# A change to a kernel

A Trainium2 kernel in raw Bass. Each change is traced through the code before it is run; then its result is given, and at the end why.

## The inputs

From the reference program:

~~~python
kernel_name = 'mk_conv_attn_hybrid_d2_conv_nhwc768_r4_8cf580'
~~~

The reference program's inputs, by name, type and shape:

~~~text
x: float32 [4, 16, 16, 192]
L0_conv_in_proj_w: float32 [192, 192]
L0_conv_conv_w: float32 [96, 1, 3, 3]
L0_conv_conv_b: float32 [96]
L0_conv_x_proj_w: float32 [4, 44, 96]
L0_conv_dt_projs_w: float32 [4, 96, 12]
L0_conv_dt_projs_b: float32 [4, 96]
L0_conv_A_logs: float32 [384, 16]
L0_conv_Ds: float32 [384]
L0_conv_out_norm_g: float32 [96]
L0_conv_out_norm_b: float32 [96]
L0_conv_out_proj_w: float32 [192, 96]
L1_attn_w_qkv: float32 [576, 192]
L1_attn_b_qkv: float32 [576]
L1_attn_w_proj: float32 [192, 192]
L1_attn_b_proj: float32 [192]
L1_attn_projection: float32 [64, 16]
L1_ffn_Wq: float32 [192, 192]
L1_ffn_bq: float32 [192]
L1_ffn_Wk: float32 [192, 192]
L1_ffn_bk: float32 [192]
L1_ffn_Wv: float32 [192, 192]
L1_ffn_bv: float32 [192]
L1_ffn_Wr: float32 [192, 12]
L1_ffn_br: float32 [12]
L1_ffn_Wo: float32 [192, 192]
L1_ffn_bo: float32 [192]
L1_ffn_ln_g: float32 [192]
L1_ffn_ln_b: float32 [192]
~~~

## The kernel

This version passes the check below. Parts that the changes do not touch are left out, as marked.

~~~python
from contextlib import ExitStack
import concourse.bass as bass
from concourse import mybir
F32 = mybir.dt.float32
BF16 = mybir.dt.bfloat16
ALU = mybir.AluOpType
ACT = mybir.ActivationFunctionType
AX_X = mybir.AxisListType.X
P = 128
IMAGES, SIDE, CH = 4, 16, 192
L = SIDE * SIDE
IMG = 2
WAYS = 2
TOK = WAYS * L
TILES = IMG * L // P
CK = CH // 2
DI, NS, RANK, DIRS = 96, 16, 12, 4
SN = 8
GRP = P // SN
GROUPS = DI // GRP
PARTS = NS // SN
UNITS = PARTS * GROUPS
PER_IMAGE = DIRS // WAYS
XROWS = RANK + 2 * NS
GN_SIZE = CH // 32
HEADS, HD, FEAT, TOPK = 12, 16, 64, 6
HPC = CK // HD
PAIRS = HEADS // 2
KERNEL_EPS = 0.001
PER_ROUND = TOPK // 2
RING = 4
SLOTS = 3
IN_SLOTS = 4
DECAY_SLOTS = 2
STATE_SLOTS = 4
Y_LAG = 3
SOFTPLUS_LINEAR = 40.0
SERIES_BELOW = 0.0025
LAG = 1
PRE_RAW, PRE_CLIP, PRE_EXP, PRE_SERIES, PRE_LN = -4, -3, -2, -1, -1
PRE_MAX, PRE_MAX_SERIES, PRE_INP = 0, 1, 2
FILL_B = (-4, 2)
SECOND_LATER = 3
AT_ROWS, AT_STEP, AT_REPEAT = 0, 3, (7, 13)
LOG_MAX = 82.0
CONST2 = 1 + HPC + TOPK
ONES = 14
BEHIND = (0, 0, 0, 0)
FIRST_STEP = 4
ADD_Y = 3
SCANS = IMAGES * PER_IMAGE
SLOT_COUNT = SCANS * UNITS
FINAL_RING = 8
ATTN_STEPS = (["yT", "yn", "gT", "o", "tn", "tT", "q0", "q1", "q2", "kv00", "kv01", "kv10", "kv11", "cx", "at", "aT",
               "p", "un", "hT", "lg", "cr"])
HEAD_STEPS = ["s0", "t0", "s1", "t1", "w"]
FFN_STEPS = ["wqk", "wv", "fq", "fk", "fv"] + HEAD_STEPS + ["fo", "rn"]
WEIGHT_STEPS = (["w_out", "w_pbd"] + [f"w_qk{i}{rc}{c}" for i in range(2) for rc in range(2) for c in range(2)]
                + ["w_v", "w_proj", "w_f0", "w_f1", "w_f2"])
PE_COST = {"q0": 2.4, "q1": 2.4, "q2": 2.4, "kv00": 2.3, "kv01": 2.3, "kv10": 2.3, "kv11": 2.3, "cx": 3, "at": 3.5, "wqk": 2,
           "wv": 2, "fq": 2.4, "fk": 1.6, "fv": 2, "o": 3, "p": 3, "lg": 4, "s0": 2.5, "s1": 2.5, "t0": 2.5, "t1": 2.5}
PE_COST_ELSE = 1.5
PE_ROOM = 4.0
FRONT_BESIDE = ((0, "conv0", 1), (1, "conv1", 1), (2, "conv2", 1), (3, "z", 0), (4, "silu", 1), (5, "z", 1), (6, "z", 2), (7, "z", 3),
                (9, "conv0", 2), (11, "conv1", 2), (13, "conv2", 2), (15, "silu", 2),
                (17, "conv0", 3), (19, "conv1", 3), (21, "conv2", 3), (23, "silu", 3))
WEIGHTS_AT = (8, 10, 12, 14, 16, 18, 20, 22, 24, 25, 26, 27, 29, 31, 33)
UNITS_AFTER = {step: 1 for step in ("q0", "q1", "q2", "kv00", "kv01", "kv10", "wqk", "wv", "fq", "fk")}
UNITS_AFTER_ELSE = 2
NO_PRODUCT = {"yn", "tn", "un", "rn", "conv0", "conv1", "silu"}
def side_work():
    beside = [[] for _ in range(SLOT_COUNT)]
    for at, step, n in FRONT_BESIDE:
        beside[at].append((step, n))
    for at, step in zip(WEIGHTS_AT, WEIGHT_STEPS):
        beside[at].append((step, 0))
    steps = ATTN_STEPS + FFN_STEPS
    at = {step: i for i, step in enumerate(steps)}
    done = [0] * IMAGES
    def may_go(n):
        if done[n] == len(steps) or n and done[n - 1] < min(len(steps), done[n] + 1 + BEHIND[n]):
            return False
        if n and steps[done[n]] == "s0" and done[n - 1] <= at["w"]:
            return False
        return n < IMG or not (done[n] == at["tT"] and done[n - IMG] <= at["fv"] or done[n] == at["un"] and done[n - IMG] <= at["fo"])
    ready = [PER_IMAGE * UNITS * (n + 1) + FIRST_STEP for n in range(IMAGES)]
    for u in range(PER_IMAGE * UNITS, SLOT_COUNT):
        held = 0.0
        for n in range(IMAGES):
            if ready[n] > u or not may_go(n):
                continue
            step = steps[done[n]]
            if step in HEAD_STEPS and at["yn"] in done or step == "yT" and any(at["s0"] <= d <= at["w"] for d in done):
                continue
            if held and held + PE_COST.get(step, PE_COST_ELSE) > PE_ROOM:
                continue
            held += PE_COST.get(step, PE_COST_ELSE)
            beside[u].append((step, n))
            done[n] += 1
            ready[n] = u + UNITS_AFTER.get(step, UNITS_AFTER_ELSE)
    rest = []
    while min(done) < len(steps):
        for n in range(IMAGES):
            if may_go(n):
                rest.append((steps[done[n]], n))
                done[n] += 1
    return beside, rest
def products(step, n):
    if step in NO_PRODUCT:
        return []
    if step in WEIGHT_STEPS:
        return [step]
    if step == "conv2":
        return [f"conv_{n}"]
    if step in HEAD_STEPS:
        heads = [] if step == "w" else range(int(step[1]), TOPK, 2)
        return {"s": [f"s{n}{j}" for j in heads], "t": [f"pt{n}{j}" for j in heads], "w": [f"pv{n}", f"pd{n}"]}[step[0]]
    return [f"{step}_{n}"]
def preparing(u, at):
    n = (u - at) // UNITS + 1
    if u == max(0, at + SECOND_LATER - (at > PRE_INP)):
        return 1
    return n if (u - at) % UNITS == 0 and 1 < n < SCANS else None
def ring_plan():
    beside, rest = side_work()
    names = ["gm0", "w_in", "gv0", "w_xp", "w_dt", "xh_0", "gm1", "gv1", "w_alog", "w_fold", "xh_1", "xh_2", "xh_3", "d0"]
    for u in range(SLOT_COUNT):
        if preparing(u, PRE_RAW):
            names.append(f"d{preparing(u, PRE_RAW)}")
        for item in beside[u]:
            names += products(*item)
    early = len(names)
    for item in rest:
        names += products(*item)
    plan, held, turn = {}, [0] * FINAL_RING, 0
    for i, name in enumerate(names):
        at = turn % (RING if i < early else FINAL_RING)
        turn = turn + 1 if i + 1 != early else 0
        plan[name] = (i, at, held[at])
        held[at] += 1
    return plan
def hybrid_kernel(nc, x, in_proj_w, conv_w, conv_b, x_proj_w, dt_w, dt_b, A_logs, Ds, norm_g, norm_b, out_proj_w,
                  w_qkv, b_qkv, w_proj, b_proj, projection, Wq, bq, Wk, bk, Wv, bv, Wr, br, Wo, bo, ln_g, ln_b, out):
    ring = ring_plan()
    x_d = x.rearrange("b h w c -> (b h w) c").rearrange("(t p) c -> p t c", p=P)
    out_d = out.rearrange("b h w c -> (b h w) c").rearrange("(t p) c -> p t c", p=P)
    with ExitStack() as ctx:
        ctx.enter_context(nc.allow_non_contiguous_dma(reason="small parameter vectors"))
        def sb(name, shape, dt=F32):
            return ctx.enter_context(nc.sbuf_tensor(name, shape, dt))
        def shared(name, *tenants):
            def words(shape, dt):
                n = 1
                for d in shape[1:]:
                    n *= d
                return n * (2 if dt == BF16 else 4) // 4
            room = sb(name, [P, max(sum(words(*t) for t in tenant) for tenant in tenants)])
            views = []
            for tenant in tenants:
                at = 0
                for shape, dt in tenant:
                    ap = room[0:shape[0], at:at + words(shape, dt)]
                    at += words(shape, dt)
                    if dt == BF16:
                        ap = ap.bitcast(BF16)
                    dims = "abcde"[:len(shape) - 1]
                    if len(dims) > 1:
# ... lines 168 to 171 left out
        def sem(name):
            return ctx.enter_context(nc.semaphore(name))
        step_rows = nc.dram_tensor("step_rows", [2, DI, 2 * TOK], F32, kind="Internal").ap()
        c_rows = nc.dram_tensor("c_rows", [2, PARTS, SN, TOK], F32, kind="Internal").ap()
        b_bc = [ctx.enter_context(nc.psum_tensor(f"b_bc{i}", [P, TOK], F32)) for i in range(PARTS)]
        drv = ctx.enter_context(nc.psum_tensor("drv", [P, TOK], F32))
        y_acc = ctx.enter_context(nc.psum_tensor("y_acc", [P, TOK], F32))
        banks = [ctx.enter_context(nc.psum_tensor(f"ring{i}", [P, TOK], F32)) for i in range(RING)]
        banks += b_bc + [drv, y_acc]
        def bank(name):
            return banks[ring[name][1]]
# ... lines 183 to 197 left out
        neg_half = sb("neg_half", [P, 8])
        a_log = sb("a_log", [P, DIRS * UNITS])
        a_neg = sb("a_neg", [P, DIRS * UNITS])
        outT = sb("outT", [DI, CH])
        dsum = sb("dsum", [DI, 1])
# ... lines 203 to 212 left out
        acc, opw, hn = shared("room_e", [([DI, L], F32), ([CK, 2, DI], F32)], [([P, TILES, CH], F32)])
        inT, dtT, yn, gt, eq = shared("room_f", [([CK, 2, CH], F32), ([RANK, DIRS, DI], F32)],
                                      [([P, TILES, DI], F32), ([1, HEADS, HEADS], F32), ([1, HEADS, HEADS], F32)])
        inw, xpw, dtw, alog, ze, tn = shared("room_h", [([DI, 2, CH], F32), ([XROWS, DIRS, DI], F32), ([DI, DIRS, RANK], F32),
                                                        ([DIRS * UNITS, P], F32)], [([P, 2, DI], F32)],
                                             [([P, TILES, CH], F32)])
        gT = sb("gT", [DI, TOK])
# ... lines 220 to 222 left out
        xpad = xpad.rearrange("p b (y x) -> p b y x", x=SIDE + 2)
        fq = [sb(f"fq{i}", [CK, 2, L]) for i in range(IMG)]
        fk = [sb(f"fk{i}", [CK, L]) for i in range(IMG)]
        fv = [sb(f"fv{i}", [P, 2, TOPK, 2 * HD]) for i in range(IMG)]
        wsv = [sb(f"wsv{i}", [CK + 1, 2, CK]) for i in range(IMG)]
# ... lines 228 to 277 left out
        S = {n: sem("s_" + n) for n in (
# ... lines 279 to 290 left out
        free = [sem(f"s_free{i}") for i in range(FINAL_RING)]
        beside, rest = side_work()
        def fetched(eng, name):
            eng.wait_ge(S["filled"], ring[name][0] + 1)
        def reuse(eng, name):
            _, at, held = ring[name]
            if held:
                eng.wait_ge(free[at], held)
        def taken(eng, name):
            eng.wait_ge(freed(name), ring[name][2] + 1)
        def freed(name):
            return free[ring[name][1]]
        def round_of(n, j):
            return j // 2, n * TOPK + j % 2 * PER_ROUND + j // 2
        def round_before(n, j):
            return (n, j - 1) if j % 2 else (n - 1, j + 1) if n else None
        def gated(eng, n):
            if n:
                taken(eng, f"conv_{n}")
            else:
                eng.wait_ge(S["xs0"], 1)
        def unit(u):
            n, g = u // UNITS, u % UNITS
            return n // PER_IMAGE, n % PER_IMAGE, g // GROUPS, g % GROUPS
        def key_count(n, step):
            return 4 * (n // IMG) + 2 * int(step[2]) + int(step[3]) + 1
        block = ctx.enter_context(nc.Block())
        @block.sync
        def _(sp):
# ... lines 320 to 350 left out
            def keep_c(n):
                taken(sp, f"d{n}")
                sp.dma_start(c_rows[n % 2].rearrange("i s t -> (i s) t"), step2[DI:, 0, :]).then_inc(S["c_kept"], 16)
            def repeat_c(n, i):
                sp.wait_ge(S["c_kept"], 16 * (n + 1))
                if n:
                    sp.wait_ge(S["outp"], UNITS * (n - 1) + GROUPS * (i + 1))
                sp.dma_start(c_rep[:, i, :], c_rows[n % 2, i].unsqueeze(0).to_broadcast([GRP, SN, TOK])).then_inc(S["c_there"][i], 16)
            def keep_step(n):
                sp.wait_ge(S["step"], n + 1)
                if n >= 2:
                    sp.wait_ge(S["decay"], UNITS * (n - 1))
                sp.dma_start(step_rows[n % 2], step2[0:DI, :, :].rearrange("p a t -> p (a t)")).then_inc(S["step_kept"], 16)
            def repeat_step(u):
                _, _, _, g = unit(u)
                n = u // UNITS
                if u % UNITS == 0:
                    sp.wait_ge(S["step_kept"], 16 * (n + 1))
                if u >= IN_SLOTS:
                    sp.wait_ge(S["decay"], u - IN_SLOTS + 1)
                    sp.wait_ge(S["drive"], u - IN_SLOTS + 1)
                rows = step_rows[n % 2, GRP * g:GRP * (g + 1), :]
                sp.dma_start(in_rep[:, u % IN_SLOTS, :, :].rearrange("p a t -> p (a t)"),
                             rows.unsqueeze(1).to_broadcast([GRP, SN, 2 * TOK])).then_inc(S["in_there"][u % IN_SLOTS], 16)
# ... lines 375 to 402 left out
        def _(pool):
# ... lines 404 to 431 left out
            def inv_sqrt(dst, src, ready, count, done):
                pool.wait_ge(S[ready], count)
                g.tensor_tensor(dst, src, neg_half[0:dst.shape[0], 0:dst.shape[1]], ALU.pow).then_inc(S[done], 1)
# ... lines 435 to 447 left out
            def orders(n):
                gated(pool, n)
                g.tensor_copy(xs[:, n, 1, :].rearrange("p (x y) -> p x y", x=SIDE),
                              xs[:, n, 0, :].rearrange("p (y x) -> p x y", x=SIDE)).then_inc(S["xs"], 1)
            def series(n):
                pool.wait_ge(S["sp_exp"], n + 1)
                pool.wait_ge(S["sp_max"], n)
                g.tensor_scalar(sps[:], spe[:], -0.5, 1.0, ALU.mult, ALU.add).then_inc(S["sp_t"], 1)
                pool.wait_ge(S["sp_t"], n + 1)
                g.tensor_tensor(sps[:], sps[:], spe[:], ALU.mult).then_inc(S["sp_s"], 1)
            def weigh(u):
                _, _, part, c16 = unit(u)
                if c16 == 0:
                    pool.wait_ge(S["c_there"][part], 16 * (u // UNITS + 1))
                pool.wait_ge(S["state"], u + 1)
                if u >= SLOTS:
                    pool.wait_ge(S["y_mm"], u - SLOTS + 1)
                g.tensor_tensor(outp[:, u % SLOTS, :], state[:, u % STATE_SLOTS, :], c_rep[:, part, :],
                                ALU.mult).then_inc(S["outp"], 1)
            def side(step, n):
                h, b = n // IMG, n % IMG
                ts = slice(2 * b, 2 * b + 2)
                if step == "silu":
                    orders(n)
                for at, (tag, where) in enumerate((("y", "yT"), ("t", "o"), ("u", "p"), ("r", "fo"))):
                    if step == where:
                        inv_sqrt(rs[:, at, ts], mv[:, at, ts, 1], "eps_" + tag, n + 1, "rsqrt_" + tag)
                if step == "yn":
                    pool.wait_ge(S["norm_y"], 3 * (n + 1))
                    g.tensor_tensor(yn[:, ts, :], yn[:, ts, :], z[:, n, :, :], ALU.mult).then_inc(S["gate"], 1)
                if step == "rn":
                    pool.wait_ge(S["norm_r"], 4 * (n + 1))
                    g.tensor_tensor(res[:, ts, :], res[:, ts, :], x_tok[:, 2 * n:2 * n + 2, :], ALU.add).then_inc(S["fin"], 1)
# ... lines 481 to 494 left out
        def _(act):
            a = nc.scalar
            def evac(name, *copies):
                fetched(act, name)
                for dst, src in copies:
                    ins = a.copy(dst, src)
                ins.then_inc(freed(name), 1)
# ... lines 502 to 508 left out
            def group_normed(n):
                for c in range(2):
                    s = 2 * n + c
                    a.activation(xnT[:, c, n * L:(n + 1) * L], gn_banks[n][0:CK, c * L:(c + 1) * L],
                                 ACT.Identity, bias=gbi[:, s:s + 1], scale=grs[:, s:s + 1]).then_inc(S["xn"], 1)
            def pad(n):
                act.wait_ge(S["const"], 8)
                evac(f"xh_{n}", (xpad[:, n, 1:SIDE + 1, 1:SIDE + 1],
                                 bank(f"xh_{n}")[0:DI, 0:L].rearrange("p (y x) -> p y x", y=SIDE)))
# ... lines 518 to 573 left out
            def pre_raw(n):
                fetched(act, f"d{n}")
                if n > 0:
                    act.wait_ge(S["step_kept"], 16 * n)
                    act.wait_ge(S["c_kept"], 16 * n)
                for e in range(WAYS):
                    k = WAYS * (n % PER_IMAGE) + e
                    ins = a.activation(step2[0:DI, 0, e * L:(e + 1) * L], bank(f"d{n}")[0:DI, e * L:(e + 1) * L], ACT.Identity,
                                       bias=dtb[:, k:k + 1])
                ins.then_inc(S["raw"], 1)
                a.copy(step2[DI:, 0, :], bank(f"d{n}")[DI:DI + NS, :]).then_inc(freed(f"d{n}"), 1)
            def pre_softplus(n):
                act.wait_ge(S["sp_in"], n + 1)
                if n > 0:
                    act.wait_ge(S["sp_s"], n)
                a.activation(spe[:], spl[:], ACT.Exp).then_inc(S["sp_exp"], 1)
                act.wait_ge(S["sp_exp"], n + 1)
                a.activation(spl[:], spe[:], ACT.Ln, bias=1.0).then_inc(S["sp_ln"], 1)
# ... lines 592 to 604 left out
            def turned_probs(n, j):
                if n:
                    act.wait_ge(S["weighed"], n)
                name = f"pt{n}{j}"
                evac(name, (probT[:, j % 2, j // 2, :], bank(name)[:, :]))
            def exp_scores(n, j):
                i, count = round_of(n, j)
                name = f"s{n}{j}"
                act.wait_ge(S["prob_max"], count + 1)
                before = round_before(n, j)
                if before:
                    fetched(act, "pt%d%d" % before)
                for q in range(2):
                    a.activation(prob[:, i, q, :], bank(name)[:, q * L:(q + 1) * L], ACT.Exp,
                                 bias=nmax[:, i, q:q + 1]).then_inc(S["prob"] if q == 0 else freed(name), 1)
            def side(step, n):
                h, b = n // IMG, n % IMG
                name = f"{step}_{n}"
# ... lines 623 to 634 left out
                elif step == "hT":
                    fetched(act, name)
                    for c in range(2):
                        a.activation(hT[0:CK, c, img], bank(name)[0:CK, c * L:(c + 1) * L], ACT.Copy,
                                     accum_out=rin[0:CK, c, b:b + 1]).then_inc(S["router_in"] if c == 0 else freed(name), 1)
                elif step[:2] == "kv":
                    t, j = 2 * b + int(step[2]), int(step[3])
# ... lines 642 to 700 left out
        def _(dve):
# ... lines 702 to 707 left out
            def turned_stats(n, c):
                if c == 0:
                    dve.wait_ge(S["gn_turned"], n + 1)
                v.bn_stats(gst[:, 2 * n + c, :], gn_banks[n][0:CK, c * L:(c + 1) * L]).then_inc(S["gn_stats"], 1)
            def collected(first, last, count):
                dve.wait_ge(S["gn_stats"], count)
                for s in range(2 * first, 2 * last):
                    v.bn_aggr(gmv[:, s, :], gst[:, s, :]).then_inc(S["gn_agg"], 1)
            def group_deviations(i, cols):
                w = cols.stop - cols.start
                fetched(dve, f"gm{i}")
                dve.wait_ge(S["gn_agg"], cols.stop)
                v.tensor_copy(gmean[:, cols], bank(f"gm{i}")[0:CK, 0:w]).then_inc(freed(f"gm{i}"), 1)
                taken(dve, f"gm{i}")
                v.tensor_tensor(gdv[:, cols], gmv[:, cols, 0], gmean[:, cols], ALU.subtract).then_inc(S["gn_dev"], 1)
                dve.wait_ge(S["gn_dev"], 2 * i + 1)
                v.tensor_tensor(gsq[:, cols], gdv[:, cols], gdv[:, cols], ALU.mult).then_inc(S["gn_dev"], 1)
                dve.wait_ge(S["gn_dev"], 2 * i + 2)
                v.tensor_tensor(gva[:, cols], gsq[:, cols], gmv[:, cols, 1], ALU.add).then_inc(S["gn_var"], 1)
            def group_rsqrt(i, cols):
                fetched(dve, f"gv{i}")
                v.tensor_scalar(gve[:, cols], bank(f"gv{i}")[0:CK, 0:cols.stop - cols.start], 1e-5, None, ALU.add).then_inc(freed(f"gv{i}"), 1)
                taken(dve, f"gv{i}")
                v.tensor_scalar(gmean[:, cols], gmean[:, cols], -1.0, None, ALU.mult).then_inc(S["gn_eps"], 1)
            def group_bias(i, cols):
                dve.wait_ge(S["gn_rsqrt"], i + 1)
                v.tensor_tensor(gbi[:, cols], gmean[:, cols], grs[:, cols], ALU.mult).then_inc(S["gn_bias"], 1)
# ... lines 735 to 756 left out
            def front(step, h):
                if step == "silu":
                    dve.wait_ge(S["conv_e"], 3 * (h + 1))
                    fetched(dve, f"conv_{h}")
                    v.scalar_tensor_tensor(xs[:, h, 0, :], bank(f"conv_{h}")[0:DI, 0:L], cb[:, 0:1], sg[:], ALU.add,
                                           ALU.mult).then_inc(freed(f"conv_{h}"), 1)
                if step == "z":
                    dve.wait_ge(S["z_kept"], h + 1)
                    dve.wait_ge(S["gate_e"], 2 * (h + 1))
                    v.tensor_tensor(z[:, h, :, :], z[:, h, :, :], ze[:], ALU.mult).then_inc(S["gate_s"], 1)
            def weights(step):
                if step == "w_out":
                    dve.wait_ge(S["w_qkv"], 48)
                    dve.wait_ge(S["ident"], 1)
                    v.tensor_copy(prep[:], proj[:].unsqueeze(1).to_broadcast([FEAT, HPC, HD])).then_inc(S["repl"], 1)
                    v.tensor_copy(irep[:], ident[0:FEAT, 0:FEAT].unsqueeze(1).to_broadcast([FEAT, HPC, FEAT])).then_inc(S["repl"], 1)
                if step == "w_pbd":
                    fetched(dve, "w_pbd")
                    dve.wait_ge(S["const"], 8)
                    v.scalar_tensor_tensor(pbd[:], bank("w_pbd")[0:CK, 0:HPC * FEAT], float(HD) ** -0.25,
                                           pmask[:].rearrange("p a b -> p (a b)"), ALU.mult, ALU.mult).then_inc(freed("w_pbd"), 1)
# ... lines 778 to 787 left out
            fetched(dve, "w_alog")
            v.tensor_scalar(a_log[:], bank("w_alog")[:, 0:DIRS * UNITS], LOG_MAX, None, ALU.min).then_inc(freed("w_alog"), 1)
            group_rsqrt(1, others)
            dve.wait_ge(S["conv_e"], 3)
# ... lines 792 to 798 left out
            def pre_clip(n):
                dve.wait_ge(S["raw"], n + 1)
                v.tensor_scalar(spl[:], step2[0:DI, 0, :], SOFTPLUS_LINEAR, None, ALU.min).then_inc(S["sp_in"], 1)
            def pre_ln(n):
                dve.wait_ge(S["sp_ln"], n + 1)
                v.scalar_tensor_tensor(spl[:], spe[:], SERIES_BELOW, spl[:], ALU.is_ge, ALU.mult).then_inc(S["sp_l"], 1)
            def pre_max(n):
                dve.wait_ge(S["sp_l"], 2 * n + 1)
                v.tensor_tensor(step2[0:DI, 0, :], step2[0:DI, 0, :], spl[:], ALU.max).then_inc(S["sp_l"], 1)
            def pre_max_series(n):
                dve.wait_ge(S["sp_l"], 2 * n + 2)
                dve.wait_ge(S["sp_s"], n + 1)
                v.tensor_tensor(step2[0:DI, 0, :], step2[0:DI, 0, :], sps[:], ALU.max).then_inc(S["sp_max"], 1)
            def pre_inp(n):
                dve.wait_ge(S["sp_max"], n + 1)
                dve.wait_ge(S["xs"], n // PER_IMAGE + 1)
                v.tensor_tensor(step2[0:DI, 1, :], step2[0:DI, 0, :], xs[:, n // PER_IMAGE, :, :].rearrange("p e l -> p (e l)"),
                                ALU.mult).then_inc(S["step"], 1)
            def drive_of(u):
                _, _, part, c16 = unit(u)
                slot = u % IN_SLOTS
                if c16 == 0:
                    dve.wait_ge(S["b_there"], PARTS * (u // UNITS) + part + 1)
                dve.wait_ge(S["in_there"][slot], 16 * (u // IN_SLOTS + 1))
                if u:
                    dve.wait_ge(S["state"], u)
                v.tensor_tensor(drv[:, :], in_rep[:, slot, 1, :], b_bc[part][:, :], ALU.mult).then_inc(S["drive"], 1)
            def scan(u):
                dve.wait_ge(S["drive"], u + 1)
                dve.wait_ge(S["decay"], u + 1)
                if u >= STATE_SLOTS:
                    dve.wait_ge(S["outp"], u - STATE_SLOTS + 1)
                back = unit(u)[1]
                order = slice(None, None, -1) if back else slice(None)
                held = decay[:, back, u % DECAY_SLOTS, :, :].rearrange("p e l -> p (e l)")
                v.tensor_tensor_scan(state[:, u % STATE_SLOTS, :][:, order], held[:, order], drv[:, :][:, order],
                                     0.0, ALU.mult, ALU.add).then_inc(S["state"], 1)
            def add_y(n):
                b = n % IMG
                dve.wait_ge(S["y_mm"], PER_IMAGE * UNITS * (n + 1))
                if n == 0:
                    dve.wait_ge(S["small"], 1)
                if n >= IMG:
                    fetched(dve, f"yT_{n - IMG}")
                v.scalar_tensor_tensor(y_sum[:, b, :], xs[:, n, 0, :], dsum[:, 0:1], y_acc[0:DI, 0:L],
                                       ALU.mult, ALU.add).then_inc(S["y_part"], 1)
                dve.wait_ge(S["y_part"], n + 1)
                turned = y_sum[:, b, :].rearrange("p (y x) -> p x y", x=SIDE)
                v.tensor_tensor(turned, turned, y_acc[0:DI, L:2 * L].rearrange("p (x y) -> p x y", x=SIDE),
                                ALU.add).then_inc(S["y_ev"], 1)
            def statistics(n, i, src_of, tag, eps):
                b = n % IMG
                for t in range(2):
                    v.bn_stats(mst[:, i, 2 * b + t, :], src_of(t)).then_inc(S["stat_" + tag], 1)
                dve.wait_ge(S["stat_" + tag], 2 * (n + 1))
                for t in range(2):
                    v.bn_aggr(mv[:, i, 2 * b + t, :], mst[:, i, 2 * b + t, :]).then_inc(S["agg_" + tag], 1)
                dve.wait_ge(S["agg_" + tag], 2 * (n + 1))
                v.tensor_scalar(mv[:, i, 2 * b:2 * b + 2, 1], mv[:, i, 2 * b:2 * b + 2, 1], eps, None, ALU.add).then_inc(S["eps_" + tag], 1)
            def normed(n, i, dst, src_of, tag):
                b = n % IMG
                dve.wait_ge(S["rsqrt_" + tag], n + 1)
                for t in range(2):
                    v.tensor_scalar(dst[:, 2 * b + t, :], src_of(t), mv[:, i, 2 * b + t, 0:1], rs[:, i, 2 * b + t:2 * b + t + 1],
                                    ALU.subtract, ALU.mult).then_inc(S["norm_" + tag], 1)
            def normed_affine(n, i, dst, src_of, tag, gain, bias, product=None):
                b = n % IMG
                dve.wait_ge(S["rsqrt_" + tag], n + 1)
                dve.wait_ge(S["w_gb"], 64)
                each = 3 if product else 4
                for t in range(2):
                    v.scalar_tensor_tensor(dst[:, 2 * b + t, :], src_of(t), mv[:, i, 2 * b + t, 0:1], gain, ALU.subtract,
                                           ALU.mult).then_inc(freed(product) if product and t == 1 else S["norm_" + tag], 1)
                dve.wait_ge(S["norm_" + tag], each * n + each - 2)
                if product:
# ... lines 874 to 877 left out
            def residual(dst, src, name):
                fetched(dve, name)
                v.tensor_tensor(dst, src, bank(name)[:, 0:2 * CH].rearrange("p (t c) -> p t c", t=2), ALU.add).then_inc(freed(name), 1)
                taken(dve, name)
# ... lines 882 to 910 left out
            def row_max(n, j):
                i, count = round_of(n, j)
                name = f"s{n}{j}"
                fetched(dve, name)
                before = round_before(n, j)
                if before:
                    taken(dve, "s%d%d" % before)
                v.tensor_reduce(nmax[:, i, :], bank(name)[:, :].rearrange("p (q k) -> p q k", q=2), AX_X, ALU.max,
                                negate=True).then_inc(S["prob_max"], 1)
            def keep_heads(n):
                p = n % IMG
                dve.wait_ge(S["weighed"], n + 1)
                v.reciprocal(inv_den[:], bank(f"pd{n}")[0:CK, 0:L]).then_inc(freed(f"pd{n}"), 1)
                taken(dve, f"pd{n}")
                v.tensor_tensor(cT[p][0:CK, :], bank(f"pv{n}")[0:CK, 0:L], inv_den[:], ALU.mult).then_inc(freed(f"pv{n}"), 1)
            def side(step, n):
                h, b = n // IMG, n % IMG
                p = b
# ... lines 929 to 933 left out
                elif step in ("z", "silu"):
                    front(step, n)
                elif step == "yT":
                    fetched(dve, name)
                    statistics(n, 0, lambda t: bank(name)[:, t * DI:(t + 1) * DI], "y", 1e-5)
                elif step == "yn":
                    src = f"yT_{n}"
                    normed_affine(n, 0, yn, lambda t: bank(src)[:, t * DI:(t + 1) * DI], "y", gb[:, 0, 0:DI], gb[:, 0, DI:], src)
                elif step == "o":
                    residual(tk, tk, name)
# ... lines 944 to 956 left out
                elif step == "at":
# ... lines 958 to 961 left out
                    for t in range(2):
                        v.tensor_tensor(ao[:, 2 * b + t, :].rearrange("p (h d) -> p h d", d=HD), src[:, t, :, 0:HD],
                                        arec[:, 2 * b + t, :].unsqueeze(2).to_broadcast([P, HEADS, HD]),
                                        ALU.mult).then_inc(S["att"] if t == 0 else freed(name), 1)
                elif step == "p":
                    residual(tk, tk, name)
# ... lines 968 to 972 left out
                elif step == "cr":
# ... lines 974 to 985 left out
                    if n >= IMG:
                        fetched(dve, f"wv_{n - IMG}")
                    for i in range(2):
                        v.tensor_tensor(sel_m[:, b, i, :, :], dmatch[:].unsqueeze(1).to_broadcast([CK, TOPK, HD]),
                                        hot[:, 0, i, b, :].unsqueeze(2).to_broadcast([CK, TOPK, HD]), ALU.mult).then_inc(S["sel"], 1)
                        v.tensor_tensor(sel_u[:, b, i, :, :], dmatch[:].unsqueeze(1).to_broadcast([CK, TOPK, HD]),
                                        hot[:, 1, i, b, :].unsqueeze(2).to_broadcast([CK, TOPK, HD]), ALU.mult).then_inc(S["sel"], 1)
                elif step in ("s0", "s1"):
                    for j in range(int(step[1]), TOPK, 2):
                        row_max(n, j)
                elif step == "w":
                    keep_heads(n)
                elif step == "fo":
                    if h:
                        dve.wait_ge(S["outd"][b], 16 * h)
                    residual(res[:, ts, :], hn[:, ts, :], name)
                    statistics(n, 3, lambda t: res[:, 2 * b + t, :], "r", 1e-12)
                elif step == "rn":
                    normed_affine(n, 3, res, lambda t: res[:, 2 * b + t, :], "r", gb[:, 1, :], gb[:, 2, :])
            pre_clip(0)
            dve.wait_ge(S["sp_exp"], 1)
            v.tensor_scalar(sps[:], spe[:], -0.5, 1.0, ALU.mult, ALU.add).then_inc(S["sp_t"], 1)
            dve.wait_ge(S["sp_t"], 1)
            v.tensor_tensor(sps[:], sps[:], spe[:], ALU.mult).then_inc(S["sp_s"], 1)
            pre_ln(0)
            pre_max(0)
            pre_max_series(0)
            pre_inp(0)
            for u in range(SLOT_COUNT):
                if u % (PER_IMAGE * UNITS) == ADD_Y and u > UNITS:
                    add_y(u // (PER_IMAGE * UNITS) - 1)
                drive_of(u)
                scan(u)
                for at, part in ((PRE_CLIP, pre_clip), (PRE_LN, pre_ln), (PRE_MAX, pre_max), (PRE_MAX_SERIES, pre_max_series), (PRE_INP, pre_inp)):
                    if preparing(u, at):
                        part(preparing(u, at))
                for item in beside[u - LAG] if u >= LAG else []:
                    side(*item)
            add_y(IMAGES - 1)
            for item in beside[SLOT_COUNT - LAG]:
                side(*item)
            for item in rest:
                side(*item)
        @block.tensor
        def _(pe):
            t_ = nc.tensor
            idn = ident[:]
            def begin(name):
                reuse(pe, name)
                return bank(name)
            def done(ins):
                ins.then_inc(S["filled"], 1)
            pe.wait_ge(S["ident"], 1)
            def turn_input(n):
                pe.wait_ge(S["x"][n], 16)
                for c in range(2):
                    for t in range(2):
                        ins = t_.transpose(gn_banks[n][0:CK, c * L + t * P:c * L + (t + 1) * P],
                                           x_tok[:, 2 * n + t, c * CK:(c + 1) * CK], idn)
                ins.then_inc(S["gn_turned"], 1)
            def group_means(i, cols):
                b_ = begin(f"gm{i}")
                pe.wait_ge(S["const"], 8)
                pe.wait_ge(S["gn_agg"], cols.stop)
                done(t_.matmul(b_[0:CK, 0:cols.stop - cols.start], avg6[:], gmv[:, cols, 0], start=True, stop=True))
            def group_vars(i, cols):
                b_ = begin(f"gv{i}")
                pe.wait_ge(S["gn_var"], i + 1)
                done(t_.matmul(b_[0:CK, 0:cols.stop - cols.start], avg6[:], gva[:, cols], start=True, stop=True))
            def inner(n):
                b_ = begin(f"xh_{n}")
                pe.wait_ge(S["xn"], 2 * (n + 1))
                for c in range(2):
                    ins = t_.matmul(b_[0:DI, 0:L], inT[:, c, 0:DI], xnT[:, c, n * L:(n + 1) * L], start=(c == 0), stop=(c == 1))
                done(ins)
            one, others = slice(0, 2), slice(2, 8)
            turn_input(0)
# ... lines 1063 to 1087 left out
            pe.wait_ge(S["w_alog"], 32)
            done(t_.transpose(b_[:, 0:DIRS * UNITS], alog[:], ident[0:DIRS * UNITS, 0:DIRS * UNITS]))
            b_ = begin("w_fold")
            taken(pe, "w_dt")
# ... lines 1092 to 1094 left out
            def front(step, n):
                b_ = begin(f"{step}_{n}")
                pe.wait_ge(S["xn"], 2 * (n + 1))
                for t in range(2):
                    for c in range(2):
                        at = n * L + t * P
                        ins = t_.matmul(b_[:, t * DI:(t + 1) * DI], xnT[:, c, at:at + P], inT[:, c, DI:2 * DI],
                                        start=(c == 0), stop=(c == 1))
                done(ins)
            def weights(name):
# ... lines 1105 to 1118 left out
                elif name in ("w_v", "w_proj"):
                    w, base = (qkvw, 4) if name == "w_v" else (pjw, 0)
                    if name == "w_proj":
                        pe.wait_ge(S["w_proj"], 32)
                    for c in range(2):
                        for o in range(2):
                            ins = t_.transpose(b_[0:CK + c, (2 * c + o) * CK:(2 * c + o + 1) * CK],
                                               w[:, base + o, c * CK:(c + 1) * CK + c], ident[0:CK, 0:CK])
                else:
                    pe.wait_ge(S["w_ffn"], 96)
                    for oc in range(2):
# ... lines 1130 to 1133 left out
            def way(b_, n, e):
                i, k = n // PER_IMAGE, WAYS * (n % PER_IMAGE) + e
                if e:
                    pe.wait_ge(S["xs"], i + 1)
                else:
                    gated(pe, i)
                return t_.matmul(b_[0:DI + NS, e * L:(e + 1) * L], pre_w[:, k, :], xs[:, i, e, :], start=True, stop=True)
            def pre(n):
                b_ = begin(f"d{n}")
                for e in range(WAYS):
                    ins = way(b_, n, e)
                done(ins)
            def fill_b(n, part):
                if n:
                    pe.wait_ge(S["drive"], UNITS * (n - 1) + GROUPS * (part + 1))
                i = n // PER_IMAGE
                pe.wait_ge(S["xs"], i + 1)
                for e in range(WAYS):
                    k = WAYS * (n % PER_IMAGE) + e
                    ins = t_.matmul(b_bc[part][:, e * L:(e + 1) * L], w_b[:, k, part, :], xs[:, i, e, :], start=True, stop=True)
                ins.then_inc(S["b_there"], 1)
            def sum_states(u):
                n, back, part, c16 = unit(u)
                g = u % (PER_IMAGE * UNITS)
                pe.wait_ge(S["outp"], u + 1)
                if g == 0 and n > 0:
                    pe.wait_ge(S["y_ev"], n)
                at = DI - GRP - GRP * c16
                t_.matmul(y_acc[0:DI, :], band[:, at:at + DI], outp[:, u % SLOTS, :],
                          start=(g == 0), stop=(g == PER_IMAGE * UNITS - 1)).then_inc(S["y_mm"], 1)
            def scores(n, r):
                p = n % IMG
                heads = range(r, TOPK, 2)
                banks_ = [begin(f"s{n}{j}") for j in heads]
                for q in range(2):
                    for j, b_ in zip(heads, banks_):
                        rows = slice(2 * HD * (j // 2), 2 * HD * (j // 2 + 1))
                        ins = t_.matmul(b_[:, q * L:(q + 1) * L], fq[p][rows, r, q * P:(q + 1) * P], fk[p][rows, :],
                                        start=True, stop=True)
                        if q == 1:
                            done(ins)
            def turn_probs(n, r):
                p = n % IMG
                for j in range(r, TOPK, 2):
                    b_ = begin(f"pt{n}{j}")
                    taken(pe, f"s{n}{j}")
                    for kt in range(2):
                        for q in range(2):
                            ins = t_.transpose(b_[:, (2 * kt + q) * P:(2 * kt + q + 1) * P],
                                               prob[:, j // 2, q, kt * P:(kt + 1) * P], idn)
                    done(ins)
            def weigh_values(n):
# ... lines 1186 to 1190 left out
                for r in range(2):
                    for kt in range(2):
                        for dst in ("pv", "pd"):
                            for j in range(r, TOPK, 2):
                                at = 2 * HD * (j // 2)
                                held = fv[p][:, kt, j, :] if dst == "pv" else one_of[:, r, :, :].rearrange("p e d -> p (e d)")
                                ins = t_.matmul(bank(f"{dst}{n}")[at:at + 2 * HD, 0:L], held, probT[:, r, j // 2, kt * L:(kt + 1) * L],
                                                start=(r == 0 and kt == 0), stop=(r == 1 and kt == 1))
                            if r == 0 and kt == 1:
                                done(ins)
                ins.then_inc(S["weighed"], 1)
            def turn(b_, src, b):
                for c in range(2):
                    for t in range(2):
                        ins = t_.transpose(b_[0:CK, c * L + t * P:c * L + (t + 1) * P], src[:, 2 * b + t, c * CK:(c + 1) * CK], idn)
                done(ins)
            def side(step, n):
                h, b = n // IMG, n % IMG
                p = b
                if step[:4] == "conv":
                    third = int(step[4])
                    b_ = begin(f"conv_{n}") if third == 0 else bank(f"conv_{n}")
                    if third == 0:
                        taken(pe, f"xh_{n}")
# ... lines 1215 to 1236 left out
                at0 = b * L
                if step == "yT":
                    pe.wait_ge(S["y_ev"], n + 1)
                    for t in range(2):
                        ins = t_.transpose(b_[:, t * DI:(t + 1) * DI], y_sum[:, b, t * P:(t + 1) * P], ident[0:DI, 0:DI])
                    done(ins)
                elif step == "gT":
                    pe.wait_ge(S["gate"], n + 1)
                    for t in range(2):
                        ins = t_.transpose(b_[0:DI, t * P:(t + 1) * P], yn[:, 2 * b + t, :], idn)
                    done(ins)
                elif step == "o":
# ... lines 1249 to 1307 left out
                elif step == "cr":
# ... lines 1309 to 1313 left out
                    done(ins)
                elif step == "wqk":
                    pe.wait_ge(S["sel"], 4 * (n + 1))
                    for i in range(2):
# ... lines 1318 to 1322 left out
                    done(ins)
                elif step == "wv":
                    for c in range(2):
                        for o in range(2):
# ... lines 1327 to 1331 left out
                    done(ins)
                elif step in ("fq", "fk"):
                    taken(pe, f"wqk_{n}")
                    for u, which in enumerate((0, 1) if step == "fq" else (2,)):
                        for c in range(2):
                            ins = t_.matmul(b_[0:CK, u * L:(u + 1) * L], wsel[p][0:CK + c, c, which, :],
                                            hT[0:CK + c, c, at0:at0 + L], start=(c == 0), stop=(c == 1))
                    done(ins)
                elif step == "fv":
                    taken(pe, f"wv_{n}")
                    for t in range(2):
                        for c in range(2):
                            ins = t_.matmul(b_[:, t * CK:(t + 1) * CK], hT[0:CK + c, c, at0 + t * P:at0 + (t + 1) * P],
                                            wsv[p][0:CK + c, c, :], start=(c == 0), stop=(c == 1))
                    done(ins)
                    for w in "qkv":
                        taken(pe, f"f{w}_{n}")
                elif step == "fo":
                    taken(pe, f"pv{n}")
                    for q in range(2):
                        ins = t_.matmul(b_[:, q * CH:(q + 1) * CH], cT[p][:, q * P:(q + 1) * P], wos[p][:], start=True, stop=True)
                    done(ins)
            for n in range(1, IMAGES):
                inner(n)
            b_ = begin("d0")
            taken(pe, "w_xp")
            taken(pe, "w_fold")
            for e in range(WAYS):
                ins = way(b_, 0, e)
            done(ins)
            pe.wait_ge(S["xn"], 2 * IMAGES)
            for part in range(PARTS):
                fill_b(0, part)
            pe.wait_ge(S["const2"], CONST2)
            pe.wait_ge(S["ones"], ONES)
            for u in range(SLOT_COUNT):
                if u >= Y_LAG:
                    sum_states(u - Y_LAG)
                for part in range(PARTS):
                    n = (u - FILL_B[part]) // UNITS
                    if (u - FILL_B[part]) % UNITS == 0 and 0 < n < SCANS:
                        fill_b(n, part)
                if preparing(u, PRE_RAW):
                    pre(preparing(u, PRE_RAW))
                for item in beside[u]:
                    side(*item)
            for u in range(SLOT_COUNT - Y_LAG, SLOT_COUNT):
                sum_states(u)
            pe.wait_ge(S["y_ev"], IMAGES)
            for item in rest:
                side(*item)
_INS = ["x"] + ["L0_conv_" + n for n in ("in_proj_w", "conv_w", "conv_b", "x_proj_w", "dt_projs_w", "dt_projs_b", "A_logs",
                                         "Ds", "out_norm_g", "out_norm_b", "out_proj_w")]
_INS += ["L1_attn_" + n for n in ("w_qkv", "b_qkv", "w_proj", "b_proj", "projection")]
_INS += ["L1_ffn_" + n for n in ("Wq", "bq", "Wk", "bk", "Wv", "bv", "Wr", "br", "Wo", "bo", "ln_g", "ln_b")]
_OUTS = [((4, 16, 16, 192), "float32")]
def kernel(**inputs):
    import numpy as _np
    import concourse.bacc as _bacc
    from concourse import mybir as _mybir
    from concourse.bass_utils import run_bass_kernel_spmd as _run
    nc = _bacc.Bacc("TRN2", target_bir_lowering=False, num_devices=1)
    arrays, args = {}, []
    for name in _INS:
        a = _np.ascontiguousarray(inputs[name])
        arrays[f"in_{name}_dram"] = a
        args.append(nc.dram_tensor(f"in_{name}_dram", a.shape, _mybir.dt.from_np(a.dtype), kind="ExternalInput").ap())
    for i, (shape, dtype) in enumerate(_OUTS):
        dt = _mybir.dt.from_np(_np.dtype(dtype))
        args.append(nc.dram_tensor(f"out_{i}_dram", shape, dt, kind="ExternalOutput").ap())
    hybrid_kernel(nc, *args)
    r = _run(nc, [arrays], core_ids=[0])
    got = tuple(r.results[0][f"out_{i}_dram"] for i in range(len(_OUTS)))
    return got[0]
~~~

## The check

Each version is built for the chip and then run in the instruction-level simulator with its race detector on. The run must end, and the outputs must be finite and agree with the reference within bounds. A version can fail by a data race, a semaphore race, a deadlock, NaN or inf, wrong values, a read of memory that it has not written, or a refusal by the build. The simulator fills memory that was never written with NaN and refuses most reads of bytes that still belong to an earlier tile.

## Change 1, to the kernel above

~~~diff
--- before.py
+++ after.py
@@ -65,8 +65,8 @@
                 (9, "conv0", 2), (11, "conv1", 2), (13, "conv2", 2), (15, "silu", 2),
                 (17, "conv0", 3), (19, "conv1", 3), (21, "conv2", 3), (23, "silu", 3))
 WEIGHTS_AT = (8, 10, 12, 14, 16, 18, 20, 22, 24, 25, 26, 27, 29, 31, 33)
-UNITS_AFTER = {step: 1 for step in ("q0", "q1", "q2", "kv00", "kv01", "kv10", "wqk", "wv", "fq", "fk")}
-UNITS_AFTER_ELSE = 2
+UNITS_AFTER = {step: 2 for step in ("yT", "yn", "o", "p", "s0", "s1", "fo")}
+UNITS_AFTER_ELSE = 1
 NO_PRODUCT = {"yn", "tn", "un", "rn", "conv0", "conv1", "silu"}
 def side_work():
     beside = [[] for _ in range(SLOT_COUNT)]
@@ -125,10 +125,10 @@
     beside, rest = side_work()
     names = ["gm0", "w_in", "gv0", "w_xp", "w_dt", "xh_0", "gm1", "gv1", "w_alog", "w_fold", "xh_1", "xh_2", "xh_3", "d0"]
     for u in range(SLOT_COUNT):
+        for item in beside[u]:
+            names += products(*item)
         if preparing(u, PRE_RAW):
             names.append(f"d{preparing(u, PRE_RAW)}")
-        for item in beside[u]:
-            names += products(*item)
     early = len(names)
     for item in rest:
         names += products(*item)
@@ -1019,11 +1019,9 @@
                 for at, part in ((PRE_CLIP, pre_clip), (PRE_LN, pre_ln), (PRE_MAX, pre_max), (PRE_MAX_SERIES, pre_max_series), (PRE_INP, pre_inp)):
                     if preparing(u, at):
                         part(preparing(u, at))
-                for item in beside[u - LAG] if u >= LAG else []:
+                for item in beside[u]:
                     side(*item)
             add_y(IMAGES - 1)
-            for item in beside[SLOT_COUNT - LAG]:
-                side(*item)
             for item in rest:
                 side(*item)
         @block.tensor
@@ -1365,7 +1363,11 @@
             pe.wait_ge(S["const2"], CONST2)
             pe.wait_ge(S["ones"], ONES)
             for u in range(SLOT_COUNT):
-                if u >= Y_LAG:
+                if u % (PER_IMAGE * UNITS) == Y_LAG:
+                    sum_states(u - Y_LAG)
+                for item in beside[u]:
+                    side(*item)
+                if u >= Y_LAG and u % (PER_IMAGE * UNITS) != Y_LAG:
                     sum_states(u - Y_LAG)
                 for part in range(PARTS):
                     n = (u - FILL_B[part]) // UNITS
@@ -1373,8 +1375,6 @@
                         fill_b(n, part)
                 if preparing(u, PRE_RAW):
                     pre(preparing(u, PRE_RAW))
-                for item in beside[u]:
-                    side(*item)
             for u in range(SLOT_COUNT - Y_LAG, SLOT_COUNT):
                 sum_states(u)
             pe.wait_ge(S["y_ev"], IMAGES)
~~~

### Trace

1. The hunks, in order.
   - `UNITS_AFTER` is inverted: two slots after yT, yn, o, p, s0, s1 and fo, one slot otherwise. This moves every attention and FFN step in `beside` and `rest`, and so the ring banks.
   - `ring_plan` lists a slot's side products before its `d{n}`.
   - The vector loop runs `beside[u]` instead of `beside[u - LAG]`, and the tail call goes.
   - The tensor loop runs sides before `sum_states(u-3)`, `fill_b` and `pre`. Where u%24==3, `sum_states` stays first.

2. Constants: GROUPS=6, UNITS=12, 24 units per image, 96 slots. `d1` is at slot 0; d2 to d7 are at 8, 20, 32, 44, 56, 68. Does the plan still match the order in which `filled` is raised? In each slot the tensor engine now runs the sides, then `pre`, and the plan lists them the same way. `fill_b` and `sum_states` do not touch `filled`. The two hunks agree.

3. Convolutions begin at conv0 but are numbered at conv2. Can another product enter their bank meanwhile?
   - conv_1: index 15, bank 3, begun at slot 0. d1 is index 14, bank 2.
   - Then z0..z3 are 16–19, w_out is 20 (bank 0), d2 is 21 (bank 1), w_pbd is 22, the first w_qk is 23, and conv_2 is 24 in bank 0. It begins at slot 9, after w_out's release; 21–23 use banks 1, 2, 3.
   - conv_3: index 30, bank 2, begun at slot 17. Products 27, 28 and 29 use banks 3, 0 and 1, and the prior tenant, 26, is from slot 16.
   
   No collision is found.

4. Schedule by hand.
   - Image 0: yT28, yn30, gT32, o33, tn35, tT36, q 37–39, kv 40–43, cx44, at45, aT46, p47, un49, hT50, lg51, cr52, wqk53, wv54, fq55, fk56, fv57, s0 58, t0 60, s1 61, t1 63, w64, fo65, rn67.
   - Image 1: yT52, yn54, gT56, o59, tn61, tT62, q0 64, q1 65, q2 66, kv 67–70, cx71, at72, aT73, p74, un76, hT77, lg78, cr79, wqk80, wv81, fq82, fk83, fv84, s0 85, t0 87, s1 88, t1 90, w91, fo92, rn94.
   - Image 2: yT76, then yn79 because lg costs 4, gT81, o86, tn88, tT89, q0 91, q1 92, q2 93, kv00 94, kv01 95.
   - Image 3 starts in `rest`.

5. yT keeps its bank until yn. Does a fourth following product fall before yn, so that the tensor engine waits on a yn behind it?
   - Image 0: only w_f0 (29).
   - Image 1: wqk53 and wv54.
   - Image 2: hT, lg and cr make exactly three; the fourth, wqk80, comes after yn79 in vector order, and no d is there.
   - Image 3: eight banks and one product between.
   
   There is no cycle, though image 2 has no slack.

6. Heads: s0 takes three banks at 58. o takes the fourth at 59, then pt00 returns to s00's bank, released by `exp_scores`. `round_before` for j=1 needs pt00, made at slot 60 before s1 at 61. `may_go` holds the next image's s0 until w.

7. Do sides before `sum_states(u-3)` close a loop? Side u needs vector side u-1 at the latest. That follows `scan(u-1)`, which needs `outp` u-4, or `weigh(u-5)`, which needs `y_mm` u-7, or `sum_states(u-8)`. The tensor engine has already issued `sum_states(u-4)`. `drive_of(12)` needs fill_b at slot 8, and `drive_of(18)` the one at 14. These are far enough ahead.

8. y_acc: `add_y(0)` at vector slot 27 waits `y_mm` 24, raised by `sum_states(23)` in tensor slot 26. `sum_states(24)` opens slot 27 and waits `y_ev` 1, raised by `add_y(0)` before `drive_of(27)`. yT at 28 then finds `y_ev`. The same holds at 51 and 75. The group start still waits for the reader, as the PSUM page of the Trainium skill requires of two engines on one bank.

9. Vector side u without lag: a product of slot u is already ahead of the tensor engine's later work. Silu and z wait on scalar-engine sides of the slot; printed decay buffering of two requires at most `scan(u)`, already issued. yn waits for a pool rsqrt started two slots earlier. The scalar and pool loops are left out, so their placement cannot be checked.

10. Tail: `beside[95]` now runs inside slot 95, so dropping the tail call loses nothing. `pe.wait_ge(S["y_ev"], IMAGES)` still stands before `rest` takes over b_bc, drv and y_acc. Room sharing: yn30 comes long after z3 at 7, and hn at 49 after w_out at 8. Explicit waits on values remain.

11. No fault follows from printed lines. The riskiest place is the yT_2 bank with three products before yn; `PE_ROOM` and the ring of four leave wqk_1 just behind it, and `reuse` covers the bytes. The forecast is a pass, with residual deadlock risk in the unseen loops.

Verdict before the run: it passes the check (chance of passing: 80 in 100).

### Result

The version passed the check. It also gave the right result on a Trainium2 chip.

## Why change 1 passed

A near version failed with a data race:

~~~text
PsumBankConflict: PSUM bank conflict (core 0): Activation READ(ring0) and the earlier PE WRITE(ring0) both use PSUM bank 4, partitions 0-31, and nothing orders them: the earlier instruction is PE instruction #90 and engine Activation is only synchronized with PE instructions through #85.
Prior Instruction I-3500 :  PE Matmult wait:S[s_xs]>=2 out=[dt.float32@ring0_set+256:[[512, 112], [1, 256]]] in=[dt.float32@xs_set+768:[[2048, 96], [1, 256]], dt.float32@pre_w_set+112:[[448, 96], [1, 112]]] start_tensor_calc=True stop_tensor_calc=True tile_size=(128, 128) tile_position=(0, 0)  update:S[s_filled]++1
[cut]
~~~

From that version to this one:

~~~diff
--- before.py
+++ after.py
@@ -126,8 +126,8 @@
     names = ["gm0", "w_in", "gv0", "w_xp", "w_dt", "xh_0", "gm1", "gv1", "w_alog", "w_fold", "xh_1", "xh_2", "xh_3", "d0"]
     for u in range(SLOT_COUNT):
+        for item in beside[u]:
+            names += products(*item)
         if preparing(u, PRE_RAW):
             names.append(f"d{preparing(u, PRE_RAW)}")
-        for item in beside[u]:
-            names += products(*item)
     early = len(names)
     for item in rest:
~~~

The risk is in the numbering. `fetched` waits for `ring[name][0] + 1` on the single counter `S["filled"]`, so the names in `ring_plan` must stand in the order in which the tensor engine issues its products. This version runs `side(*item)` before `pre(...)` in each slot, and `ring_plan` adds `products(*item)` before the `d` name. The two orders agree.

The near version listed the `d` name first. At slot 8 its plan gave d2 index 20 (bank ring0) and w_out index 21, while the tensor engine filled w_out first. `filled` then reached 21 on w_out, and `fetched(act, "d2")` in `pre_raw` passed before the d2 matmuls.

The message fits. The unordered PE write goes to `ring0_set+256` from `xs_set+768` (image 1, way 1) with `pre_w_set+112` (k = 1), which is `way(b_, 2, 1)` of d2. Activation was synchronized only through #85, not #90; that #85 belongs to w_out is likely, since its lines are left out.

In this version w_out is index 20 and d2 is 21, so the wait for 22 includes d2's last matmul. The counter rule comes from the code. The message shows the missing order, and the PSUM page forbids two engines on one bank and quadrant at once. The near version on a chip: not run.

The trace in hindsight. The forecast was right. Step 2 decided it: it compared the plan with the order in which `filled` is raised and found agreement, and step 3 has w_out at 20 and d2 at 21, the pair the near version swapped. The slots in step 4 and the ring counts in steps 3 and 5 recount correctly.

Step 9 is false in "two slots earlier" for image 2: yT is at 76 and yn at 79, three slots. Step 7 leaves out fv's wait in its own slot, `taken(pe, f"f{w}_{n}")` for `w` in `"qkv"`; the code that frees fv is not printed. Step 1 is false in "moves every attention and FFN step": under the old table yT, yn and gT of image 0 already stood at 28, 30 and 32.

Step 9 also rested on left-out scalar and pool loops. The passing run settles the deadlock doubt left in steps 9 and 11 for this program.

To carry over. When products counted by one shared semaphore are reordered on the issuing engine, recompute each product's planned index against the new issue order in a slot that holds both kinds, here a side product and a `d` product.
